# A change to a kernel

A Trainium2 kernel in raw Bass. Each change is traced through the code before it is run; then its result is given, and at the end why.

## The inputs

The reference program's inputs, by name, type and shape:

~~~text
x: float32 [2, 256, 64, 64]
L0_conv_gn_scale: float32 [256]
L0_conv_gn_bias: float32 [256]
L0_conv_w_qkv: float32 [768, 256]
L0_conv_b_qkv: float32 [768]
L0_conv_w_proj: float32 [256, 256]
L0_conv_b_proj: float32 [256]
L1_conv_bn1_g: float32 [256]
L1_conv_bn1_b: float32 [256]
L1_conv_qkv_dw: float32 [256, 1, 3, 3]
L1_conv_qkv_pw: float32 [768, 256]
L1_conv_rel_table: float32 [961, 8]
L1_conv_nq_g: float32 [8, 32]
L1_conv_nq_b: float32 [8, 32]
L1_conv_nk_g: float32 [8, 32]
L1_conv_nk_b: float32 [8, 32]
L1_conv_out_dw: float32 [256, 1, 3, 3]
L1_conv_out_pw: float32 [256, 256]
L1_conv_bn2_g: float32 [256]
L1_conv_bn2_b: float32 [256]
L1_conv_mlp_w: float32 [256, 256]
L2_conv_Wq: float32 [128, 256]
L2_conv_bq: float32 [128]
L2_conv_Wk: float32 [128, 256]
L2_conv_bk: float32 [128]
L2_conv_Wv: float32 [128, 256]
L2_conv_bv: float32 [128]
L2_conv_Wcat: float32 [1, 256]
L2_conv_Wexp: float32 [256, 128]
L2_conv_bexp: float32 [256]
L3_conv_gamma: float32 [256]
L3_conv_beta: float32 [256]
~~~

## The kernel

This version passes the check below. Parts that the changes do not touch are left out, as marked.

~~~python
from contextlib import ExitStack
import concourse.bass as bass
from concourse import mybir
F32 = mybir.dt.float32
BF16 = mybir.dt.bfloat16
U32 = mybir.dt.uint32
ALU = mybir.AluOpType
ACT = mybir.ActivationFunctionType
AX = mybir.AxisListType
ds = bass.ds
P = 128
B, C, IMG = 2, 256, 64
HW = IMG * IMG
KT = C // P
TB = 512
NTB = HW // TB
# ... lines 17 to 26 left out
SUBS = TB // P
# ... lines 28 to 48 left out
assert max(PROJ_SLOTS) < TURN_SLOT
HEADS1, RS = 8, 16
D1 = C // HEADS1
NKEY = RS * RS
JT = NKEY // P
REP = IMG // RS
TABLE = 2 * RS - 1
# ... lines 56 to 63 stand in the diff
PERIOD = 5
PERIOD_ROWS = int(PERIOD * RATIO)
GROUPS = RS // PERIOD
assert PERIOD_ROWS == PERIOD * RATIO and GROUPS * PERIOD + 1 == RS and GROUPS * PERIOD_ROWS + 1 == IMG
E2 = C // 2
NSEL = C // 32
EPS_L3 = 1e-5
BIAS_RUN = (RS - 1) * TABLE + RS + (P // RS) * TABLE
# ... lines 72 to 82 left out
def build(nc, x, w_qkv_t, w_proj_t, vectors, w1_t, w_out_t, mlp_t, k_norm, rel_table, w2_qk, w2_v_t, w2_exp_t, out):
    ctx = ExitStack()
    with ctx:
        def sb(name, shape, dt=F32):
            return ctx.enter_context(nc.sbuf_tensor(name, shape, dt))
        def sem(name):
            return ctx.enter_context(nc.semaphore(name))
        X = sb("X", [P, B, KT, HW])
        vec = sb("vec", [P, NVEC])
        ident = sb("ident", [P, P])
        ones = sb("ones", [P, P])
        mean8 = sb("mean8", [P, P])
        mean32 = sb("mean32", [P, P])
        first_stats = sb("first_stats", [P, KT, NTB, 6])
        eps = sb("eps", [P, 2])
        def col(name, k=0, n=1):
            return vec[:, VEC[name] + k:VEC[name] + k + n]
# ... lines 100 to 119 left out
        late = carver(0, ARENA_WORDS)
# ... lines 121 to 148 left out
        max_cols = early([P, SUBS, LO_ROW + 1], BF16)
        ident_bf = early([P, P], BF16)
        H = late([P, KT, PAD, PAD])
# ... lines 152 to 161 stand in the diff
        q_mean = late([P, KT, HEADS1])
        rows_n, part_n = KT * RS * IMG, KT * (PERIOD - 1) * GROUPS * IMG
        shared = late([P, rows_n + part_n])
# ... lines 165 to 190 stand in the diff
        c2 = late([P, 4])
        relu_h = carve(KT * TB, "k", "n", k=KT)
        xsum = late([P, B, KT, NTB])
# ... lines 194 to 216 left out
        bank = [st[0][:, 0, :], st[0][:, 1, :], st[1][:, 0, :], st[1][:, 1, :], mx[0][:, :], mx[1][:, :],
                pvo[:, :], misc[:, :]]
# ... lines 219 to 261 left out
        o_norm_ready = sem("o_norm_ready")
        proj_ready = sem("proj_ready")
        y_added = sem("y_added")
# ... lines 265 to 270 stand in the diff
        var1_ready = sem("var1_ready")
        sd1_ready = sem("sd1_ready")
        affine1_ready = sem("affine1_ready")
        border_ready = sem("border_ready")
        diag_ready = sem("diag_ready")
# ... lines 276 to 278 left out
        conv_taken = sem("conv_taken")
        conv_step = sem("conv_step")
        zi_ready = sem("zi_ready")
        kv_ready = sem("kv_ready")
        v_got = sem("v_got")
        k_var_ready = sem("k_var_ready")
        k_sd_ready = sem("k_sd_ready")
        kn_ready = sem("kn_ready")
        kk_ready = sem("kk_ready")
        kvm_ready = sem("kvm_ready")
        kvc_ready = sem("kvc_ready")
# ... lines 290 to 300 stand in the diff
        x_added = sem("x_added")
        mlp_in = sem("mlp_in")
        mlp_ready = sem("mlp_ready")
# ... lines 304 to 331 left out
        def pvs(g, j):
            return g * NPAIR + (j + 1 + NBUF)
        def pool_summed(g, j):
# ... lines 335 to 344 stand in the diff
        @block.sync
        def _(sp):
            sp.dma_start(vec[:, :], vectors).then_inc(weights_loaded, 16)
            for b in range(B):
                for k in range(KT):
                    sp.dma_start(X[:, b, k, :], x_t[b, :, k, :]).then_inc(x_loaded[b], 16)
                if b == 0:
                    sp.dma_start(wqkv[:, :, :], w_qkv_t.rearrange("(k p) o -> p k o", p=P)).then_inc(weights_loaded, 16)
                    sp.dma_start(wproj[:, :, :], w_proj_t.rearrange("(k p) o -> p k o", p=P)).then_inc(weights_loaded, 16)
                    for half in range(2):
# ... lines 355 to 365 stand in the diff
                    src = bass.AP(first.tensor, first.offset, [[1, RS], [TABLE * TABLE, HEADS1], [1, BIAS_RUN]])
                    sp.dma_start(table[r * RS:(r + 1) * RS, :, 0:BIAS_RUN], src).then_inc(table_loaded, 16)
            def store_out():
                for b in range(B):
                    for k in range(KT):
                        sp.wait_ge(out_ready[k], b + 1)
                        sp.dma_start(out_t[b, :, k, :], X[:, b, k, :]).then_inc(stored, 16)
                sp.wait_ge(stored, 16 * B * KT)
# ... lines 374 to 379 stand in the diff
            pool.memset(eps[:, 0:1], EPS_BN).then_inc(consts_ready, 1)
            pool.memset(eps[:, 1:2], EPS_LN).then_inc(consts_ready, 1)
            pool.memset(ones[:, :], 1.0).then_inc(consts_ready, 1)
            pool.memset(ident[:, :], 0.0).then_inc(pool_chain, 1)
            pool.memset(mean8[:, :], 1.0 / GROUP0).then_inc(pool_chain, 1)
            pool.memset(mean32[:, :], 1.0 / 32).then_inc(pool_chain, 1)
            pool.wait_ge(pool_chain, 3)
            pool.affine_select(out=ident[:, :], in_=ident[:, :], compare_op=ALU.not_equal, fill=1.0,
                               base=0, pattern=[[-1, P]], channel_multiplier=1).then_inc(ident_ready, 1)
            chain = 3
            for m, n in ((mean8, GROUP0), (mean32, 32)):
                blocks = m[:, :].rearrange("p (a c) -> p a c", c=n)
                pool.affine_select(out=blocks, in_=blocks, compare_op=ALU.is_ge, fill=0.0, base=0,
                                   pattern=[[-n, P // n], [0, n]], channel_multiplier=1).then_inc(pool_chain, 1)
                chain += 1
                pool.wait_ge(pool_chain, chain)
                pool.affine_select(out=blocks, in_=blocks, compare_op=ALU.is_ge, fill=0.0, base=n - 1,
                                   pattern=[[n, P // n], [0, n]], channel_multiplier=-1).then_inc(consts_ready, 1)
            def later_constants():
# ... lines 399 to 409 stand in the diff
                for j in range(1, POOL_PAIRS):
                    pool.wait_ge(exp_done, exps(g, j))
                    if j == 1:
                        pool.wait_ge(pool_total_ready, g + 1)
                        pool.tensor_tensor(acc_pool[:, :, :], prob[:, 0, :, :], prob[:, 1, :, :],
                                           ALU.add).then_inc(pool_sums, 2)
                    else:
                        pool.wait_ge(pool_sums, pool_summed(g, j - 1))
                        pool.tensor_tensor(acc_pool[:, :, :], acc_pool[:, :, :], prob[:, j % NBUF, :, :],
                                           ALU.add).then_inc(pool_sums, 1)
                pool.wait_ge(pool_sums, pool_summed(g, POOL_PAIRS - 1))
                pool.tensor_tensor(pool_total[:, :], acc_pool[:, 0, :], acc_pool[:, 1, :],
                                   ALU.add).then_inc(pool_total_ready, 1)
# ... lines 423 to 436 left out
            pool.memset(H[:, :, :, :], 0.0).then_inc(border_ready, 1)
            later_constants()
        @block.scalar
        def _(act):
            def attention_layer():
                def prepare(hh, tail):
# ... lines 443 to 446 left out
                    for i in range(NTB):
                        cols = slice(i * TB, (i + 1) * TB)
                        act.wait_ge(qk_ready, hh * NTB + (i + 1))
                        for dst, half in ((q_hh[q, cols], q), (k_hl[k, cols], k)):
                            act.activation(dst, st[i // 2 % 2][half, i % 2, :], ACT.Identity,
                                           bias=b_head[half, 0:1]).then_inc(hi_done, 1)
                        act.wait_ge(hi_done, (hh * NTB + i) * PARTS + 2)
                        for dst, src in ((q_hh[k, cols], q_hh[q, cols]), (k_h1[k, cols], k_hl[k, cols])):
                            act.activation(dst, src, ACT.Copy).then_inc(hi_done, 1)
                        act.wait_ge(v_ready, hh * NTB + (i + 1))
                        act.activation(v_sb[:, SUBS * i:SUBS * (i + 1), :],
                                       pvo[:, 0:SUBS * DH].rearrange("p (s d) -> p s d", d=DH),
                                       ACT.Copy).then_inc(v_copied, 1)
# ... lines 460 to 463 left out
                def copy_out(g):
                    act.wait_ge(pv_done, pvs(g, NPAIR - 1))
                    act.activation(o_raw[:, :], pvo[:, :], ACT.Copy).then_inc(o_copied, 1)
                def step(g, tb, tail, turn):
                    for j in range(NPAIR):
# ... lines 469 to 474 left out
                        act.activation(prob[:, j % NBUF, :, :], st[j % 2][:, :, :], ACT.Exp,
                                       scale=SCALE0).then_inc(exp_done, 1)
# ... lines 477 to 480 left out
                def steps(hh):
# ... lines 482 to 487 left out
                act.sem_inc(o_copied, 1)
                for b in range(B):
                    act.wait_ge(group_var_ready, b + 1)
                    act.activation(gn[:, 3, :], misc[:, 4:4 + KT], ACT.Sqrt, bias=eps[:, 0:1]).then_inc(sd_ready, 1)
# ... lines 492 to 497 left out
            def later_layers():
                def sqrt_of(dst, src, e):
                    return act.activation(dst, src, ACT.Sqrt, bias=eps[:, e:e + 1])
                def fill_h(b):
                    if b > 0:
                        act.wait_ge(conv_step, conv_steps(2 * b, 0))
                        act.wait_ge(conv_part, convs(2 * b, 0))
                    for k in range(KT):
# ... lines 506 to 530 stand in the diff
                    act.wait_ge(affine1_ready, 1)
# ... lines 532 to 539 stand in the diff
                    with act.Fori(0, NTB) as i:
                        n = (i + b * NTB) * KT
                        act.wait_ge(mlp_ready, n + KT)
                        for k in range(KT):
                            act.activation(relu_h[:, k, :], X[:, b, k, ds(i * TB, TB)], ACT.Relu,
                                           scale=bn[:, 2, k:k + 1], bias=bn[:, 3, k:k + 1]).then_inc(mlp_in, 1)
                def gates(b):
                    for i in range(NTB):
# ... lines 548 to 551 left out
                        act.activation(s_relu[:, :], bank[n % 2][:, :], ACT.Relu, bias=c2[:, 1:2]).then_inc(s_relu_ready, 1)
# ... lines 553 to 558 left out
                def layer23():
# ... lines 560 to 567 left out
                    sqrt_of(st3[:, 3, :, :], st3[:, 2, :, :], 0).then_inc(sd3_ready, 1)
                    act.wait_ge(affine3_ready, 1)
                    for b in range(B):
                        act.activation(X[:, b, 0, :], X[:, b, 0, :], ACT.Identity, scale=st3[:, 4, 0, b:b + 1],
                                       bias=st3[:, 5, 0, b:b + 1]).then_inc(out_ready[0], 1)
# ... lines 573 to 577 left out
        def _(dve):
            def attention_layer():
# ... lines 580 to 584 left out
                dve.sem_inc(mx_free, 2)
                dve.sem_inc(dve_sums, DVE_PAIRS)
                dve.sem_inc(y_added, KT)
# ... lines 588 to 593 left out
                dve.tensor_copy(ident_bf[:, :], ident[:, :]).then_inc(consts_ready, 1)
                def group_norm(b):
# ... lines 596 to 613 left out
                    dve.tensor_tensor(gn[:, 4, :], gn[:, 4, :], gn[:, 1, :], ALU.add).then_inc(ch_spread_ready, 1)
# ... lines 615 to 622 left out
                    dve.tensor_tensor(b_v[:, :], misc[:, 16:16 + KT], col("b_v", 0, KT), ALU.add).then_inc(bv_ready, 1)
                    dve.wait_ge(out_bias_ready, b + 1)
                    dve.tensor_tensor(b_out[:, :], misc[:, 24:24 + KT], col("b_proj", 0, KT), ALU.add).then_inc(b_out_ready, 1)
# ... lines 626 to 685 left out
                def invert(g):
                    dve.wait_ge(total_turned, g + 1)
                    dve.reciprocal(inv_cols[:, :], misc[:, 0:SUBS]).then_inc(inv_ready, 1)
# ... lines 689 to 692 left out
                def add_out(g, tb, m, to):
                    dve.wait_ge(proj_ready, g * KT + (m + 1))
                    y = Y[:, m, ds(tb * TB, TB)]
                    dve.tensor_tensor(to[:, m, ds(tb * TB, TB)], misc[:, :], y, ALU.add).then_inc(y_added, 1)
# ... lines 697 to 715 left out
                def steps(hh, to, spare=None):
# ... lines 717 to 739 left out
                for b in range(B):
# ... lines 741 to 751 left out
                    dve.sem_inc(layer0_done, 1)
                    dve.wait_ge(layer0_done, b + 1)
            def later_layers():
                chain1 = [0]
                def link1(ins):
                    chain1[0] += 1
                    ins.then_inc(dve1_chain, 1)
                    dve.wait_ge(dve1_chain, chain1[0])
                def batch_stats(g, beta, n):
# ... lines 761 to 777 left out
                    dve.tensor_tensor(bn[:, 3, :], col(beta, 0, KT), bn[:, 1, :], ALU.subtract).then_inc(affine1_ready, 1)
                def centre_wq():
                    for k in range(KT):
                        w = w1[:, k, 0:C].rearrange("p (h d) -> p h d", d=D1)
                        link1(dve.tensor_reduce(q_mean[:, k, :], w, AX.X, ALU.add))
                        link1(dve.tensor_scalar(q_mean[:, k, :], q_mean[:, k, :], 1.0 / D1, None, ALU.mult))
                        dve.tensor_tensor(w, w, q_mean[:, k, :].unsqueeze(2).broadcast_to([P, HEADS1, D1]),
                                          ALU.subtract).then_inc(wq1_ready, 1)
                def convolve(n, name, after=None):
# ... lines 787 to 808 stand in the diff
                            blk(i)
                    else:
                        blk(0)
                        with dve.Fori(1, NTB) as i:
# ... lines 813 to 815 left out
                def downsample(b):
                    dve.wait_ge(conv_step, conv_steps(2 * b + 1, 0))
                    if b > 0:
                        dve.wait_ge(kv_ready, b * JT)
# ... lines 820 to 823 left out
                    for k in range(KT):
                        src = Z[:, k, :].rearrange("p (r c) -> p r c", c=IMG)
                        dst = rows_i[:, k, :, :]
# ... lines 827 to 832 left out
                    for k in range(KT):
                        src = Z[:, k, :].rearrange("p (r c) -> p r c", c=IMG)
                        dst = rows_i[:, k, :, :]
# ... lines 836 to 841 left out
                    for k in range(KT):
                        src = rows_i[:, k, :, :]
                        dst = zi[:, k, :].rearrange("p (r c) -> p r c", c=RS)
# ... lines 845 to 850 left out
                    for k in range(KT):
                        src = rows_i[:, k, :, :]
                        dst = zi[:, k, :].rearrange("p (r c) -> p r c", c=RS)
                        for r, (w0, _, i0) in enumerate(weights):
                            tmp = part_i[:, k, r, 0:RS * GROUPS].rearrange("p (r g) -> p r g", g=GROUPS)
                            last = dve.scalar_tensor_tensor(
                                dst[:, :, r + 1:r + 2 + (GROUPS - 1) * PERIOD:PERIOD],
                                src[:, :, i0:i0 + 1 + (GROUPS - 1) * PERIOD_ROWS:PERIOD_ROWS], w0, tmp, ALU.mult, ALU.add)
                    link1(last)
                    for k in range(KT):
                        last = dve.tensor_copy(z_rev[:, k, :], zi[:, k, ::-1])
                    last.then_inc(zi_ready, 1)
                def keys(b):
                    def per_head(a):
# ... lines 865 to 910 stand in the diff
                        n = (i + b * NTB) * KT
                        for m in range(KT):
                            dve.wait_ge(pw_ready, n + (m + 1))
                            xx = X[:, b, m, ds(i * TB, TB)]
                            dve.tensor_tensor(xx, bank[2 + m][:, :], xx, ALU.add).then_inc(x_added, 1)
# ... lines 916 to 934 stand in the diff
                    batch_stats("bn2_g", "bn2_b", 2)
                def layer2_weights():
                    dve.wait_ge(l2_a, 1)
                    link1(dve.tensor_copy(u_col[:, :], bank[6][:, 0:KT]))
                    for k in range(KT):
                        dve.tensor_scalar(u_all[:, k, :], ones[:, :], u_col[:, k:k + 1], None, ALU.mult)
                    dve.tensor_scalar(b2all[:, 0, :], ones[:, :], col("bq"), None, ALU.mult)
                    dve.tensor_scalar(b2all[:, 1, :], ones[:, :], col("bk"), None, ALU.mult).then_inc(l2_b, 1)
# ... lines 943 to 945 left out
                    dve.tensor_scalar(c2[:, 0:1], col("bv"), float(HW), None, ALU.mult).then_inc(l2_b, 1)
# ... lines 947 to 955 left out
                def mixing(b):
# ... lines 957 to 964 left out
                    dve.tensor_tensor(v_sum[:, b:b + 1], bank[7][:, 0:1], c2[:, 0:1], ALU.add).then_inc(mix_a, 1)
# ... lines 966 to 980 left out
                def layer3():
# ... lines 982 to 990 left out
                    for b in range(B):
# ... lines 992 to 998 left out
                        for m in range(KT):
# ... lines 1000 to 1002 left out
                            else:
                                last = dve.scalar_tensor_tensor(cos[:, m, :], bank[6 + m][:, 0:C], st3[:, 0, m, b:b + 1],
                                                                cos[:, m, :], ALU.mult, ALU.add)
# ... lines 1006 to 1009 left out
                    link1(last)
                    for m in range(KT):
# ... lines 1012 to 1018 stand in the diff
                    for m in range(KT):
                        last = dve.max_index(top_i[:, m, :], top[:, m, :], cos[:, m, :])
                    link1(last)
                    link1(dve.tensor_copy(top_f[:, :, :], top_i[:, :, :]))
# ... lines 1023 to 1045 left out
                    dve.tensor_tensor(st3[:, 2, :, :], sq, st3[:, 5, :, :], ALU.subtract).then_inc(var3_ready, 1)
# ... lines 1047 to 1056 left out
                    for b in range(B):
                        dve.tensor_scalar(X[:, b, 1, :], X[:, b, 1, :], st3[:, 4, 1, b:b + 1], st3[:, 5, 1, b:b + 1],
                                          ALU.mult, ALU.add).then_inc(out_ready[1], 1)
# ... lines 1060 to 1071 left out
        def _(pe):
            def attention_layer():
                pe.wait_ge(consts_ready, CONSTS)
                pe.wait_ge(weights_loaded, 16 * 5)
                pe.sem_inc(pv_done, NBUF)
# ... lines 1077 to 1141 left out
                def unit(g, tb, u):
                    pe.wait_ge(mx_free, g * UNITS + (u + 1))
                    keys = slice(u // SUBS * TB, (u // SUBS + 1) * TB)
# ... lines 1145 to 1152 left out
                def scores(g, tb, j):
                    cols = ds(tb * TB, TB)
                    for c in range(2):
                        keys = slice((2 * j + c) * P, (2 * j + c + 1) * P)
# ... lines 1157 to 1209 left out
                def steps(hh):
# ... lines 1211 to 1222 left out
                for b in range(B):
                    group_norm(b)
                    prepare(b, b * NH, tail=False)
                    with pe.Fori(0, NH - 1) as h:
                        steps(h + b * NH)
                        prepare(b, h + (b * NH + 1), tail=True)
                    steps(b * NH + NH - 1)
                    tail_alone((b + 1) * NH * NTB - 1)
            def later_layers():
# ... lines 1232 to 1250 stand in the diff
                                             vv[:, j, m * P:(m + 1) * P], start=(j == 0), stop=(j == JT - 1))
# ... lines 1252 to 1258 stand in the diff
                        for h4 in range(P // D1):
                            h = m * (P // D1) + h4
                            for j in range(JT):
                                start = j * (P // RS) * TABLE
                                rhs = table[:, h, start:start + RS * TABLE].rearrange("p (r c) -> p r c", c=TABLE)[:, :, 0:RS]
                                last = pe.matmul(bank[4 + m][h4 * D1:(h4 + 1) * D1, 0:NKEY], vv[:, j, h * D1:(h + 1) * D1],
# ... lines 1265 to 1291 stand in the diff
                            last = pe.matmul(bank[2 + m][:, :], w_out[:, k, m * P:(m + 1) * P], Z[:, k, ds(i * TB, TB)],
                                             start=(k == 0), stop=(k == KT - 1))
# ... lines 1294 to 1307 stand in the diff
                            taps(2 * b + 1, 1, i)
                            pointwise(b, i + (-1))
                        pointwise(b, NTB - 1)
                def layer2_weights():
                    for k in range(KT):
                        pe.matmul(bank[6][:, k:k + 1], w2q[:, 0, k * P:(k + 1) * P], col("wq_c"), start=True, stop=False)
# ... lines 1314 to 1365 left out
                def layer3():
# ... lines 1367 to 1384 left out
                    for d in range(KT):
                        for m in range(KT):
                            last = pe.transpose(bank[d][:, m * P:(m + 1) * P], pick[:, m, d * P:(d + 1) * P], ident[:, :])
                        last.then_inc(pick_turned, 1)
                    pe.wait_ge(pick_t_ready, KT)
                    for m in range(KT):
                        for d in range(KT):
                            last = pe.matmul(bank[2][:, m * 4:m * 4 + 4], pick_t[:, d, m * P:(m + 1) * P],
# ... lines 1393 to 1399 stand in the diff
                for b in range(B):
                    mixing(b)
                    for i in range(NTB):
# ... lines 1403 to 1406 left out
def kernel(**inputs):
# ... lines 1408 to 1413 left out
    def taps(w):
# ... lines 1415 to 1433 left out
    w1 = g["L1_conv_qkv_pw"].reshape(3, C, C)[:, by_head].reshape(3 * C, C)
# ... lines 1435 to 1453 left out
~~~

## The check

Each version is built for the chip and then run in the instruction-level simulator with its race detector on. The run must end, and the outputs must be finite and agree with the reference within bounds. A version can fail by a data race, a semaphore race, a deadlock, NaN or inf, wrong values, a read of memory that it has not written, or a refusal by the build. The simulator fills memory that was never written with NaN and refuses most reads of bytes that still belong to an earlier tile. The race detector takes semaphore waits and drains, with what follows from them, as order. Queue order serves between TensorE's matmuls and transposes, except in the row-tile case below; on another engine it does not order a compute instruction's write after an earlier compute instruction's read, whatever the distance. It also counts as data races, when nothing orders them, two engines on one PSUM bank and 32-partition quadrant, reads included; two matmuls from different row tiles of one tiling mode into one bank and quadrant; and two Pool instructions in which different Q7 cores both read or both write the same 16 partitions, the cores being counted from each operand's start partition. A wait on an engine's compute instruction covers its earlier compute instructions. Most reads of SBUF or PSUM bytes last written under another tensor's name are refused, padding included.

## Change 1, to the kernel above

~~~diff
--- before.py
+++ after.py
@@ -56,8 +56,11 @@
 ROWS = TB // IMG
 PAD = IMG + 2
 TAPS = [(dy, dx) for dy in range(3) for dx in range(3)]
-PE_TAPS = 3
-DVE_TAPS = len(TAPS) - PE_TAPS
+PE_TAPS = (4, 3)
+VAR_ROWS = 64
+TILE_HEADS = P // D1
+assert NTB * TILE_HEADS <= VAR_ROWS
+KV_AT = 4
 EPS_BN = 1e-5
 EPS_LN = 1e-6
 RATIO = (IMG - 1) / (RS - 1)
@@ -152,10 +155,9 @@
         Z = late([P, KT, HW])
         w1 = late([P, KT, 3 * C])
         w_out = late([P, KT, C])
-        w_mlp = late([P, KT, C])
         k_gb = late([P, 2, C])
         table = late([P, HEADS1, BIAS_RUN + TABLE - RS])
-        diag = late([P, 2, KT, PE_TAPS, P])
+        diag = [late([P, KT, taps, P]) for taps in PE_TAPS]
         stats1 = late([P, KT, B, NTB, 6])
         mv1 = late([P, KT, 2])
         bn = late([P, 4, KT])
@@ -165,26 +167,31 @@
         rows_i = shared[:, 0:rows_n].rearrange("p (k r c) -> p k r c", k=KT, r=RS)
         part_i = shared[:, rows_n:].rearrange("p (k r c) -> p k r c", k=KT, r=PERIOD - 1)
         zi = late([P, KT, NKEY])
-        z_rev = late([P, KT, NKEY])
-        kn = late([P, JT, C])
+        z_rev = shared[:, 0:KT * NKEY].rearrange("p (k n) -> p k n", k=KT)
+        kn = shared[:, KT * NKEY:KT * NKEY + JT * C].rearrange("p (j c) -> p j c", j=JT)
+        k_sq = shared[:, KT * NKEY + JT * C:KT * NKEY + 2 * JT * C].rearrange("p (j c) -> p j c", j=JT)
+        o_part = shared[:, 0:2 * KT * TB].rearrange("p (a k n) -> p a k n", a=2, k=KT)
+        q_rs = shared[:, 2 * KT * TB:2 * KT * TB + TB]
+        q_sd = shared[:, 2 * KT * TB + TB:2 * KT * TB + 2 * TB]
         vv = late([P, JT, C])
-        k_sq = shared[:, 0:C]
-        k_st = late([P, 4, HEADS1])
+        k_st = late([P, 4, JT, HEADS1])
         kv = late([P, KT, P])
         kvg = late([P, KT, P])
         kv_c = late([P, KT])
         bias_v = late([P, KT, NKEY])
-        q_sq = shared[:, 0:1 * KT * TB].rearrange("p (k n) -> p k n", k=KT)
-        q_rs = shared[:, 1 * KT * TB:2 * KT * TB].rearrange("p (k n) -> p k n", k=KT)
-        q_n = shared[:, 2 * KT * TB:3 * KT * TB].rearrange("p (k n) -> p k n", k=KT)
+        q_sq = late([P, KT, TB])
+        var_cols = late([P, (NTB - 1) * TILE_HEADS + VAR_ROWS])
+        head_of = late([P, NTB * P])
         spare, used = Z[:, :, :].rearrange("p k n -> p (k n)"), [0]
         def carve(n, *names, **sizes):
             used[0] += n
             part = spare[:, used[0] - n:used[0]]
             return part.rearrange(f"p ({' '.join(names)}) -> p {' '.join(names)}", **sizes) if names else part
-        w2q = late([P, 2, C])
-        w2v = late([P, KT, E2])
-        w2e = late([P, C])
+        table_words = table[:, :, :].rearrange("p h n -> p (h n)")
+        w_mlp = table_words[:, 0:KT * C].rearrange("p (k c) -> p k c", k=KT)
+        w2q = table_words[:, KT * C:(KT + 2) * C].rearrange("p (k c) -> p k c", k=2)
+        w2v = table_words[:, (KT + 2) * C:(KT + 3) * C].rearrange("p (k c) -> p k c", k=KT)
+        w2e = table_words[:, (KT + 3) * C:(KT + 4) * C]
         u_all = carve(KT * P, "k", "c", k=KT)
         u_col = late([P, KT])
         b2all = carve(2 * P, "k", "c", k=2)
@@ -265,6 +272,7 @@
         layer0_done = sem("layer0_done")
         early_stats = sem("early_stats")
         weights1_loaded = sem("weights1_loaded")
+        weights2_loaded = sem("weights2_loaded")
         table_loaded = sem("table_loaded")
         pool1_chain = sem("pool1_chain")
         dve1_chain = sem("dve1_chain")
@@ -290,11 +298,14 @@
         bias_part = sem("bias_part")
         bias_v_ready = sem("bias_v_ready")
         q_ready = sem("q_ready")
+        q_kept = sem("q_kept")
         q_sq_ready = sem("q_sq_ready")
-        q_var_ready = sem("q_var_ready")
-        q_ln_done = sem("q_ln_done")
+        q_var_part = sem("q_var_part")
+        q_sd_ready = sem("q_sd_ready")
         q_rs_ready = sem("q_rs_ready")
-        q_n_ready = sem("q_n_ready")
+        q_rs_spread = sem("q_rs_spread")
+        q_rs_copied = sem("q_rs_copied")
+        o_scaled = sem("o_scaled")
         o_ready = sem("o_ready")
         o_placed = sem("o_placed")
         pw_ready = sem("pw_ready")
@@ -335,10 +346,13 @@
             return g * POOL_PAIRS + (POOL_PAIRS + j + 1)
         def dve_summed(g, j):
             return g * DVE_PAIRS + (DVE_PAIRS + j + 1)
+        CONSTS1 = KT * sum(PE_TAPS) + TILE_HEADS + KT + 1
         def convs(n, i):
             return (i + n * NTB) * KT
+        def dve_steps(n):
+            return KT * (len(TAPS) - PE_TAPS[n % 2] - 1)
         def conv_steps(n, i):
-            return (i + n * NTB) * (KT * (DVE_TAPS - 1))
+            return i * dve_steps(n) + NTB * sum(dve_steps(c) for c in range(n))
         x_t = x.rearrange("b (k p) h w -> b p k (h w)", p=P)
         out_t = out.rearrange("b (k p) h w -> b p k (h w)", p=P)
         block = ctx.enter_context(nc.Block())
@@ -355,11 +369,15 @@
                         sp.dma_start(wproj2[half * DH:(half + 1) * DH, :, :],
                                      w_proj_t.rearrange("(h d) o -> d h o", d=DH)).then_inc(weights_loaded, 16)
             def load_weights():
-                for dst, src in ((w1, w1_t), (w_out, w_out_t), (w_mlp, mlp_t), (w2v, w2_v_t)):
+                for dst, src in ((w1, w1_t), (w_out, w_out_t)):
                     sp.dma_start(dst[:, :, :], src.rearrange("(k p) o -> p k o", p=P)).then_inc(weights1_loaded, 16)
                 sp.dma_start(k_gb[:, :, :], k_norm).then_inc(weights1_loaded, 16)
-                sp.dma_start(w2q[:, :, :], w2_qk).then_inc(weights1_loaded, 16)
-                sp.dma_start(w2e[:, :], w2_exp_t).then_inc(weights1_loaded, 16)
+            def load_late_weights():
+                sp.wait_ge(bias_part, B * KT)
+                for dst, src in ((w_mlp, mlp_t), (w2v, w2_v_t)):
+                    sp.dma_start(dst[:, :, :], src.rearrange("(k p) o -> p k o", p=P)).then_inc(weights2_loaded, 16)
+                sp.dma_start(w2q[:, :, :], w2_qk).then_inc(weights2_loaded, 16)
+                sp.dma_start(w2e[:, :], w2_exp_t).then_inc(weights2_loaded, 16)
             def load_table():
                 for r in range(P // RS):
                     first = rel_table[:, r * TABLE:r * TABLE + BIAS_RUN]
@@ -374,6 +392,7 @@
             sp.wait_ge(layer0_done, B)
             load_weights()
             load_table()
+            load_late_weights()
             store_out()
         @block.gpsimd
         def _(pool):
@@ -399,11 +418,25 @@
                 pool.wait_ge(consts_ready, CONSTS)
                 for n, name in enumerate(("dw1", "dw2")):
                     for k in range(KT):
-                        for t in range(PE_TAPS):
-                            pool.tensor_scalar(diag[:, n, k, t, :], ident[:, :], col(name, k * 9 + t), 0.0,
+                        for t in range(PE_TAPS[n]):
+                            pool.tensor_scalar(diag[n][:, k, t, :], ident[:, :], col(name, k * 9 + t), 0.0,
                                                ALU.mult, ALU.add).then_inc(diag_ready, 1)
                 pool.iota(count[:, :], pattern=[[1, C]], base=0, channel_multiplier=0,
                           allow_small_or_imprecise_dtypes=True).then_inc(diag_ready, 1)
+                row0 = (NTB - 1) * TILE_HEADS
+                pool.memset(var_cols[:, :], 0.0).then_inc(pool1_chain, 1)
+                pool.memset(head_of[:, :], 1.0).then_inc(pool1_chain, 1)
+                pool.wait_ge(pool1_chain, 2)
+                for h in range(TILE_HEADS):
+                    pool.tensor_copy(var_cols[:, row0 + h:row0 + h + 1], mean32[:, h * D1:h * D1 + 1])\
+                        .then_inc(diag_ready, 1)
+                for half in range(KT):
+                    rows = head_of[half * VAR_ROWS:(half + 1) * VAR_ROWS, :]
+                    pool.affine_select(out=rows, in_=rows, compare_op=ALU.is_ge, fill=0.0, base=0,
+                                       pattern=[[1, NTB * P]], channel_multiplier=-D1).then_inc(pool1_chain, 1)
+                    pool.wait_ge(pool1_chain, 3 + half)
+                    pool.affine_select(out=rows, in_=rows, compare_op=ALU.is_ge, fill=0.0, base=D1 - 1,
+                                       pattern=[[-1, NTB * P]], channel_multiplier=D1).then_inc(diag_ready, 1)
             pool.sem_inc(pool_sums, POOL_PAIRS)
             pool.sem_inc(pool_total_ready, 1)
             def sums(g):
@@ -506,25 +539,34 @@
                         act.activation(H[:, k, 1:1 + IMG, 1:1 + IMG],
                                        X[:, b, k, :].rearrange("p (r c) -> p r c", c=IMG), ACT.Identity,
                                        scale=bn[:, 2, k:k + 1], bias=bn[:, 3, k:k + 1]).then_inc(h_ready, 1)
-                def keys(b):
-                    for j in range(JT):
-                        act.wait_ge(kv_ready, b * JT + j + 1)
-                        act.activation(vv[:, j, :], bank[4 + j][:, C:2 * C], ACT.Copy).then_inc(v_got, 1)
-                    for j in range(JT):
-                        act.wait_ge(k_var_ready, b * JT + j + 1)
-                        sqrt_of(k_st[:, 2, :], k_st[:, 1, :], 1).then_inc(k_sd_ready, 1)
-                def queries(b):
-                    with act.Fori(0, NTB) as i:
-                        n = (i + b * NTB) * KT
+                def keys_and_queries(b):
+                    act.wait_ge(conv_step, conv_steps(2 * b + 1, 0))
+                    for i in range(NTB):
+                        n = (b * NTB + i) * KT
                         for m in range(KT):
-                            act.wait_ge(q_ready, n + (m + 1))
-                            act.activation(q_sq[:, m, :], bank[m][:, :], ACT.Square).then_inc(q_sq_ready, 1)
+                            act.wait_ge(q_ready, n + m + 1)
+                            q_bank = bank[i % 2 * 2 + m][:, :]
+                            act.activation(H[:, m, 1 + i * ROWS:1 + (i + 1) * ROWS, 1:1 + IMG],
+                                           q_bank.rearrange("p (r c) -> p r c", c=IMG), ACT.Copy).then_inc(q_kept, 1)
+                            if i > 0:
+                                act.wait_ge(q_var_part, n - KT + m + 1)
+                            act.activation(q_sq[:, m, :], q_bank, ACT.Square).then_inc(q_sq_ready, 1)
+                        if i == KV_AT:
+                            for j in range(JT):
+                                act.wait_ge(kv_ready, b * JT + j + 1)
+                                act.activation(vv[:, j, :], bank[4 + j][:, C:2 * C], ACT.Copy).then_inc(v_got, 1)
+                    act.wait_ge(k_var_ready, b + 1)
+                    sqrt_of(k_st[:, 2, :, :], k_st[:, 1, :, :], 1).then_inc(k_sd_ready, 1)
+                    act.wait_ge(q_var_part, (b + 1) * NTB * KT)
+                    sqrt_of(q_sd[:, :], bank[7][:, :], 1).then_inc(q_sd_ready, 1)
+                def outputs(b):
+                    for i in range(NTB):
+                        n = (b * NTB + i) * KT
                         for m in range(KT):
-                            act.wait_ge(q_var_ready, n + (m + 1))
-                            act.activation(q_rs[:, m, :], bank[2 + m][:, :], ACT.Ln, bias=eps[:, 1:2])\
-                                .then_inc(q_ln_done, 1)
-                            act.wait_ge(q_ln_done, n + (m + 1))
-                            act.activation(q_rs[:, m, :], q_rs[:, m, :], ACT.Exp, scale=-0.5).then_inc(q_rs_ready, 1)
+                            act.wait_ge(q_rs_spread, n + m + 1)
+                            if i >= 2:
+                                act.wait_ge(o_placed, n - KT + m + 1)
+                            act.activation(o_part[:, i % 2, m, :], bank[m][:, :], ACT.Copy).then_inc(q_rs_copied, 1)
                 def layer1():
                     act.wait_ge(var1_ready, 1)
                     sqrt_of(bn[:, 0, :], mv1[:, :, 1], 0).then_inc(sd1_ready, 1)
@@ -532,8 +574,8 @@
                     act.wait_ge(border_ready, 1)
                     for b in range(B):
                         fill_h(b)
-                        keys(b)
-                        queries(b)
+                        keys_and_queries(b)
+                        outputs(b)
                     act.wait_ge(var1_ready, 2)
                     sqrt_of(bn[:, 0, :], mv1[:, :, 1], 0).then_inc(sd1_ready, 1)
                 def mlp(b):
@@ -787,22 +829,23 @@
                     out_of = Z
                     def blk(i):
                         steps = conv_steps(n, i)
-                        for t in range(PE_TAPS, 9):
+                        first = PE_TAPS[n % 2]
+                        for t in range(first, 9):
                             dy, dx = TAPS[t]
                             for k in range(KT):
                                 src = H[:, k, ds(i * ROWS + dy, ROWS), dx:dx + IMG]
                                 dst = out_of[:, k, ds(i * TB, TB)].rearrange("p (r c) -> p r c", c=IMG)
                                 w = col(name, k * 9 + t)
-                                if t == PE_TAPS:
+                                if t == first:
                                     dve.wait_ge(conv_part, convs(n, i) + (k + 1))
                                     part = bank[k][:, :].rearrange("p (r c) -> p r c", c=IMG)
                                     dve.scalar_tensor_tensor(dst, src, w, part, ALU.mult, ALU.add)\
                                         .then_inc(conv_taken, 1)
                                 else:
-                                    if t == PE_TAPS + 1:
+                                    if t == first + 1:
                                         dve.wait_ge(conv_taken, convs(n, i) + (k + 1 + KT))
                                     else:
-                                        dve.wait_ge(conv_step, steps + ((t - PE_TAPS - 2) * KT + k + 1))
+                                        dve.wait_ge(conv_step, steps + ((t - first - 2) * KT + k + 1))
                                     dve.scalar_tensor_tensor(dst, src, w, dst, ALU.mult, ALU.add).then_inc(conv_step, 1)
                     if after is None:
                         with dve.Fori(0, NTB) as i:
@@ -865,46 +908,62 @@
                         return a.rearrange("p (h d) -> p h d", d=D1)
                     def spread(a):
                         return a.unsqueeze(2).broadcast_to([P, HEADS1, D1])
+                    heads = "p j (h d) -> p j h d"
+                    dve.wait_ge(v_got, (b + 1) * JT)
                     for j in range(JT):
-                        dve.wait_ge(v_got, b * JT + j + 1)
-                        k_in = bank[4 + j][:, 0:C]
-                        link1(dve.tensor_reduce(k_st[:, 0, :], per_head(k_in), AX.X, ALU.add))
-                        link1(dve.tensor_scalar(k_st[:, 0, :], k_st[:, 0, :], 1.0 / D1, None, ALU.mult))
-                        link1(dve.tensor_tensor(per_head(kn[:, j, :]), per_head(k_in), spread(k_st[:, 0, :]), ALU.subtract))
-                        link1(dve.tensor_tensor(k_sq[:, :], kn[:, j, :], kn[:, j, :], ALU.mult))
-                        link1(dve.tensor_reduce(k_st[:, 1, :], per_head(k_sq[:, :]), AX.X, ALU.add))
-                        dve.tensor_scalar(k_st[:, 1, :], k_st[:, 1, :], 1.0 / D1, None, ALU.mult).then_inc(k_var_ready, 1)
-                        dve.wait_ge(k_sd_ready, b * JT + j + 1)
-                        link1(dve.reciprocal(k_st[:, 3, :], k_st[:, 2, :]))
-                        link1(dve.tensor_tensor(per_head(kn[:, j, :]), per_head(kn[:, j, :]), spread(k_st[:, 3, :]), ALU.mult))
-                        link1(dve.tensor_tensor(kn[:, j, :], kn[:, j, :], k_gb[:, 0, :], ALU.mult))
-                        dve.tensor_tensor(kn[:, j, :], kn[:, j, :], k_gb[:, 1, :], ALU.add).then_inc(kn_ready, 1)
+                        last = dve.tensor_reduce(k_st[:, 0, j, :], per_head(bank[4 + j][:, 0:C]), AX.X, ALU.add)
+                    link1(last)
+                    link1(dve.tensor_scalar(k_st[:, 0, :, :], k_st[:, 0, :, :], 1.0 / D1, None, ALU.mult))
+                    for j in range(JT):
+                        last = dve.tensor_tensor(per_head(kn[:, j, :]), per_head(bank[4 + j][:, 0:C]), spread(k_st[:, 0, j, :]),
+                                                 ALU.subtract)
+                    link1(last)
+                    link1(dve.tensor_tensor(k_sq[:, :, :], kn[:, :, :], kn[:, :, :], ALU.mult))
+                    link1(dve.tensor_reduce(k_st[:, 1, :, :], k_sq[:, :, :].rearrange(heads, d=D1), AX.X, ALU.add))
+                    dve.tensor_scalar(k_st[:, 1, :, :], k_st[:, 1, :, :], 1.0 / D1, None, ALU.mult).then_inc(k_var_ready, 1)
+                    dve.wait_ge(k_sd_ready, b + 1)
+                    link1(dve.reciprocal(k_st[:, 3, :, :], k_st[:, 2, :, :]))
+                    for j in range(JT):
+                        last = dve.tensor_tensor(per_head(kn[:, j, :]), per_head(kn[:, j, :]), spread(k_st[:, 3, j, :]), ALU.mult)
+                    link1(last)
+                    for j in range(JT):
+                        last = dve.tensor_tensor(kn[:, j, :], kn[:, j, :], k_gb[:, 0, :], ALU.mult)
+                    link1(last)
+                    for j in range(JT):
+                        last = dve.tensor_tensor(kn[:, j, :], kn[:, j, :], k_gb[:, 1, :], ALU.add)
+                    last.then_inc(kn_ready, 1)
                     for m in range(KT):
                         dve.wait_ge(kk_ready, b * KT + m + 1)
                         link1(dve.tensor_tensor(kv[:, m, :], bank[6][:, m * P:(m + 1) * P], mean32[:, :], ALU.mult))
                         dve.tensor_scalar(kvg[:, m, :], kv[:, m, :], col("nq_g", m), None, ALU.mult).then_inc(kvm_ready, 1)
+                    dve.wait_ge(q_sd_ready, b + 1)
+                    dve.reciprocal(q_rs[:, :], q_sd[:, :]).then_inc(q_rs_ready, 1)
                     dve.wait_ge(kvc_ready, b + 1)
-                    link1(dve.tensor_copy(kv_c[:, :], bank[7][:, 0:KT]))
+                    link1(dve.tensor_copy(kv_c[:, :], bank[6][:, C:C + KT]))
                     for m in range(KT):
                         dve.wait_ge(bias_part, b * KT + m + 1)
                         dve.tensor_scalar(bias_v[:, m, :], bank[4 + m][:, 0:NKEY], 1.0 / D1, kv_c[:, m:m + 1],
                                           ALU.mult, ALU.add).then_inc(bias_v_ready, 1)
                     dve.wait_ge(bias_v_ready, (b + 1) * KT)
-                def queries(b):
-                    with dve.Fori(0, NTB) as i:
-                        n = (i + b * NTB) * KT
+                def outputs(b):
+                    for i in range(NTB):
+                        n = (b * NTB + i) * KT
                         for m in range(KT):
-                            dve.wait_ge(q_rs_ready, n + (m + 1))
-                            dve.tensor_tensor(q_n[:, m, :], bank[m][:, :], q_rs[:, m, :], ALU.mult).then_inc(q_n_ready, 1)
+                            dve.wait_ge(q_rs_copied, n + m + 1)
+                            dve.wait_ge(o_ready, n + m + 1)
+                            dve.tensor_tensor(o_part[:, i % 2, m, :], bank[4 + i % 2 * 2 + m][:, :], o_part[:, i % 2, m, :],
+                                              ALU.mult).then_inc(o_scaled, 1)
                         for m in range(KT):
-                            dve.wait_ge(o_ready, n + (m + 1))
+                            dve.wait_ge(o_scaled, n + m + 1)
                             for r in range(ROWS // REP):
-                                cells = bias_v[:, m, ds((i * (ROWS // REP) + r) * RS, RS)]
-                                half = slice(r * REP * IMG, (r + 1) * REP * IMG)
+                                cell = (i * (ROWS // REP) + r) * RS
+                                row = 1 + i * ROWS + r * REP
                                 last = dve.tensor_tensor(
-                                    H[:, m, ds(i * ROWS + (1 + r * REP), REP), 1:1 + IMG].rearrange("p r (a c) -> p r a c", c=REP),
-                                    bank[4 + m][:, half].rearrange("p (r a c) -> p r a c", a=RS, c=REP),
-                                    cells.unsqueeze(1).unsqueeze(3).broadcast_to([P, REP, RS, REP]), ALU.add)
+                                    H[:, m, row:row + REP, 1:1 + IMG].rearrange("p r (a c) -> p r a c", c=REP),
+                                    o_part[:, i % 2, m, r * REP * IMG:(r + 1) * REP * IMG]
+                                    .rearrange("p (r a c) -> p r a c", a=RS, c=REP),
+                                    bias_v[:, m, cell:cell + RS].unsqueeze(1).unsqueeze(3).broadcast_to([P, REP, RS, REP]),
+                                    ALU.add)
                             last.then_inc(o_placed, 1)
                 def add_attention(b):
                     def f(i):
@@ -916,19 +975,18 @@
                     return f
                 def layer1():
                     dve.sem_inc(conv_taken, KT)
-                    dve.sem_inc(q_n_ready, KT)
                     dve.sem_inc(mlp_added, KT)
                     dve.sem_inc(x_added, KT)
                     dve.sem_inc(o_placed, KT)
                     batch_stats("bn1_g", "bn1_b", 1)
-                    dve.wait_ge(weights1_loaded, 16 * 7)
+                    dve.wait_ge(weights1_loaded, 16 * 3)
                     centre_wq()
                     for b in range(B):
                         dve.wait_ge(h_ready, (b + 1) * KT)
                         convolve(2 * b, "dw1")
                         downsample(b)
                         keys(b)
-                        queries(b)
+                        outputs(b)
                         dve.wait_ge(o_placed, (b + 1) * NTB * KT + KT)
                         convolve(2 * b + 1, "dw2", add_attention(b))
                     dve.wait_ge(x_added, B * NTB * KT + KT)
@@ -1012,7 +1070,7 @@
                         last = dve.scalar_tensor_tensor(cos[:, m, :], gram_s[:, m, :], -1.0, gram_s[:, m, :],
                                                         ALU.mult, ALU.min)
                     link1(last)
-                    dve.wait_ge(diag_ready, 2 * KT * PE_TAPS + 1)
+                    dve.wait_ge(diag_ready, CONSTS1)
                     for m in range(KT):
                         last = dve.max(top[:, m, :], cos[:, m, :])
                     link1(last)
@@ -1232,19 +1290,40 @@
                 def taps(n, name_i, i):
                     for k in range(KT):
                         pe.wait_ge(conv_taken, convs(n, i) + (k + 1))
-                        for t in range(PE_TAPS):
+                        for t in range(PE_TAPS[name_i]):
                             dy, dx = TAPS[t]
-                            last = pe.matmul(bank[k][:, :], diag[:, name_i, k, t, :],
+                            last = pe.matmul(bank[k][:, :], diag[name_i][:, k, t, :],
                                              H[:, k, ds(i * ROWS + dy, ROWS), dx:dx + IMG],
-                                             start=(t == 0), stop=(t == PE_TAPS - 1))
+                                             start=(t == 0), stop=(t == PE_TAPS[name_i] - 1))
                         last.then_inc(conv_part, 1)
+                def queries(b):
+                    pe.wait_ge(conv_step, conv_steps(2 * b + 1, 0))
+                    for i in range(NTB + 1):
+                        n = (b * NTB + i) * KT
+                        if i < NTB:
+                            if i >= 2:
+                                pe.wait_ge(q_sq_ready, n - KT)
+                            for m in range(KT):
+                                for k in range(KT):
+                                    last = pe.matmul(bank[i % 2 * 2 + m][:, :], w1[:, k, m * P:(m + 1) * P],
+                                                     Z[:, k, i * TB:(i + 1) * TB], start=(k == 0), stop=(k == KT - 1))
+                                last.then_inc(q_ready, 1)
+                        if i == KV_AT:
+                            pe.wait_ge(zi_ready, b + 1)
+                            for j in range(JT):
+                                for k in range(KT):
+                                    last = pe.matmul(bank[4 + j][:, :], z_rev[:, k, j * P:(j + 1) * P], w1[:, k, C:3 * C],
+                                                     start=(k == 0), stop=(k == KT - 1))
+                                last.then_inc(kv_ready, 1)
+                        if i > 0:
+                            pe.wait_ge(q_sq_ready, n)
+                            first = (NTB - i) * TILE_HEADS
+                            for m in range(KT):
+                                last = pe.matmul(bank[7][m * VAR_ROWS:(m + 1) * VAR_ROWS, :], var_cols[:, first:first + VAR_ROWS],
+                                                 q_sq[:, m, :], start=(i == 1), stop=(i == NTB))
+                                last.then_inc(q_var_part, 1)
                 def keys(b):
-                    pe.wait_ge(zi_ready, b + 1)
-                    for j in range(JT):
-                        for k in range(KT):
-                            last = pe.matmul(bank[4 + j][:, :], z_rev[:, k, j * P:(j + 1) * P], w1[:, k, C:3 * C], start=(k == 0), stop=(k == KT - 1))
-                        last.then_inc(kv_ready, 1)
-                    pe.wait_ge(kn_ready, (b + 1) * JT)
+                    pe.wait_ge(kn_ready, b + 1)
                     for m in range(KT):
                         for j in range(JT):
                             last = pe.matmul(bank[6][:, m * P:(m + 1) * P], kn[:, j, m * P:(m + 1) * P],
@@ -1252,7 +1331,7 @@
                     last.then_inc(kk_ready, KT)
                     pe.wait_ge(kvm_ready, (b + 1) * KT)
                     for m in range(KT):
-                        last = pe.matmul(bank[7][:, m:m + 1], kv[:, m, :], col("nq_b", m), start=True, stop=True)
+                        last = pe.matmul(bank[6][:, C + m:C + m + 1], kv[:, m, :], col("nq_b", m), start=True, stop=True)
                     last.then_inc(kvc_ready, 1)
                     pe.wait_ge(table_loaded, 16 * (P // RS))
                     for m in range(KT):
@@ -1265,27 +1344,25 @@
                                                  rhs, start=(j == 0), stop=(j == JT - 1), tile_position=(0, h4 * D1))
                         last.then_inc(bias_part, 1)
                     pe.wait_ge(bias_v_ready, (b + 1) * KT)
-                def queries(b):
-                    with pe.Fori(0, NTB) as i:
-                        n = (i + b * NTB) * KT
-                        pe.wait_ge(q_n_ready, n + KT)
+                def outputs(b):
+                    pe.wait_ge(q_rs_ready, b + 1)
+                    for i in range(NTB):
+                        n = (b * NTB + i) * KT
                         for m in range(KT):
-                            for k in range(KT):
-                                last = pe.matmul(bank[m][:, :], w1[:, k, m * P:(m + 1) * P], Z[:, k, ds(i * TB, TB)],
-                                                 start=(k == 0), stop=(k == KT - 1))
-                            last.then_inc(q_ready, 1)
+                            half = slice(m * VAR_ROWS, (m + 1) * VAR_ROWS)
+                            if i > 0:
+                                pe.wait_ge(q_rs_copied, n - KT + m + 1)
+                            pe.matmul(bank[m][:, :], head_of[half, i * P:(i + 1) * P], q_rs[half, :],
+                                      start=True, stop=True).then_inc(q_rs_spread, 1)
+                        if i >= 2:
+                            pe.wait_ge(o_scaled, n - KT)
                         for m in range(KT):
-                            pe.wait_ge(q_sq_ready, n + (m + 1))
-                            pe.matmul(bank[2 + m][:, :], mean32[:, :], q_sq[:, m, :], start=True, stop=True)\
-                                .then_inc(q_var_ready, 1)
-                        for m in range(KT):
-                            pe.wait_ge(q_n_ready, n + (m + 1 + KT))
-                            pe.wait_ge(o_placed, n + (m + 1))
-                            pe.matmul(bank[4 + m][:, :], kvg[:, m, :], q_n[:, m, :], start=True, stop=True)\
-                                .then_inc(o_ready, 1)
+                            pe.matmul(bank[4 + i % 2 * 2 + m][:, :], kvg[:, m, :],
+                                      H[:, m, 1 + i * ROWS:1 + (i + 1) * ROWS, 1:1 + IMG],
+                                      start=True, stop=True).then_inc(o_ready, 1)
                 def pointwise(b, i):
                     n = (i + b * NTB) * KT
-                    pe.wait_ge(conv_step, conv_steps(2 * b + 1, i) + KT * (DVE_TAPS - 1))
+                    pe.wait_ge(conv_step, conv_steps(2 * b + 1, i) + dve_steps(1))
                     for m in range(KT):
                         pe.wait_ge(x_added, n + (m + 1))
                         for k in range(KT):
@@ -1294,14 +1371,16 @@
                         last.then_inc(pw_ready, 1)
                 def layer1():
                     pe.sem_inc(mlp_ready, KT)
-                    pe.wait_ge(diag_ready, 2 * KT * PE_TAPS + 1)
+                    pe.wait_ge(diag_ready, CONSTS1)
                     pe.wait_ge(wq1_ready, KT)
                     for b in range(B):
                         pe.wait_ge(h_ready, (b + 1) * KT)
                         with pe.Fori(0, NTB) as i:
                             taps(2 * b, 0, i)
+                        queries(b)
                         keys(b)
-                        queries(b)
+                        pe.wait_ge(q_kept, (b + 1) * NTB * KT)
+                        outputs(b)
                         pe.wait_ge(o_placed, (b + 1) * NTB * KT + KT)
                         taps(2 * b + 1, 1, 0)
                         with pe.Fori(1, NTB) as i:
@@ -1393,7 +1472,7 @@
                                              tot3[:, d, :, :].rearrange("p q b -> p (q b)"), start=(d == 0), stop=(d == KT - 1))
                     last.then_inc(group_sums, 1)
                 layer1()
-                pe.wait_ge(weights1_loaded, 16 * 7)
+                pe.wait_ge(weights2_loaded, 16 * 4)
                 layer2_weights()
                 for b in range(B):
                     mlp(b)
~~~

### Trace

1. The hunks in order.
 - Constants: `PE_TAPS = (4, 3)`, `VAR_ROWS = 64`, `TILE_HEADS = 4`, `KV_AT = 4`.
 - Arena: `w_mlp`, `w2q`, `w2v`, `w2e` become views of `table`. `diag` becomes a list. `z_rev`, `kn`, `k_sq`, `o_part`, `q_rs`, `q_sd` are now views of `shared`. `q_sq`, `var_cols`, `head_of` are new carves, and `k_st` gains a JT axis.
 - Semaphores: `weights2_loaded`, `q_kept`, `q_var_part`, `q_sd_ready`, `q_rs_spread`, `q_rs_copied`, `o_scaled` are added; the Ln/`q_n` ones go.
 - Counts: `CONSTS1`, `dve_steps`, `conv_steps`.
 - SP: `load_late_weights`.
 - Pool: builds `var_cols` and `head_of`.
 - ACT: `keys_and_queries` and `outputs`.
 - DVE: `blk`, batched `keys`, `outputs`, and the seeds and waits of `layer1`.
 - PE: `taps`, `queries` on banks 0-3, 4-5 and 7, `keys` with `kv_c` in bank 6, `outputs` on banks 0-1 and 4-7, and the waits.

2. Space. The arena loses `z_rev` 512, `kn` 512, `w_mlp` 512, `w2q` 512, `w2v` 256 and `w2e` 256, or 2560 words. It gains 256 (`diag`, 1536 to 1792), 32 (`k_st`), 1024 + 92 + 1024. The net is -132 words. `table` has 8 × 744 = 5952 words and its views end at 6 × 256 = 1536. `shared` has 2048 + 1536 = 3584 words; `q_sd` ends at 3072.

3. Convolution counts. `dve_steps(0)` = 2 × 4 = 8 and `dve_steps(1)` = 2 × 5 = 10. `conv_steps` gives 0, 64, 144, 208 for n = 0..3 at i = 0. In dw1, `first` = 4, so t = 5..8 give 4 × 2 increments per block, which agrees. At t = 6 the wait is `steps + k + 1`, met by t = 5 on the same k. `pointwise` waits for the block's 10. PE stops at `t == PE_TAPS[name_i] - 1`, the same split.

4. Pool constants. `diag_ready` receives 14 + 1 + 4 + 2 = 21, and `CONSTS1` = 2 × 7 + 4 + 2 + 1 = 21. Could `affine_select` on partitions 64-127, whose cores count from 64, collide with the full-height `memset` or `tensor_copy`? The memsets are covered by `pool.wait_ge(pool1_chain, 2)`. The copies precede the first select of half 0, and `wait_ge(pool1_chain, 3)` covers them before half 1 starts. The second select of half 0 touches other partitions. Any other user of `pool1_chain` would be in lines left out.

5. Values of the masks. In loop i, `first = (8 - i) * 4`, so column 28 + h lands in output row 4(i-1) + h: i = 1 gives rows 0-3, i = 4 gives 12-15, i = 8 gives 28-31. `head_of` keeps row r where 32r <= col <= 32r + 31, with the partition counted within the operand. For block i and channel c this selects r = 4i + c // 32, which matches. Rows 32-63 of each half hold zero variance, so `q_sd` is sqrt(eps) there and the reciprocal is finite; `head_of` is 0 in those rows.

6. Variance accumulation in bank 7. The halves m = 0 and m = 1 are partitions 0-63 and 64-127. Does the `start` of m = 1 clear the bits of m = 0? The Trainium skill's PSUM page puts the cleared region at the bank times the quadrants written, so quadrants 2-3 only. Later matmuls with `start=False` accumulate in each half, and the `kv` matmuls between them use banks 4 and 5. ACT reads bank 7 after `q_var_part` reaches 16(b+1).

7. PE and ACT in `queries`.
 - i = 0 writes banks 0-1 after `conv_step` 64, past DVE's reads of the taps. i = 1 writes banks 2-3.
 - i = 2 waits for `q_sq_ready` 2, which covers both reads of banks 0-1, `q_kept` included.
 - ACT at i = 1 waits for `q_var_part` m+1, raised by PE in its loop i = 1 after `q_sq_ready` 2. No cycle appears.
 - At i = 4 PE waits for `zi_ready`, which DVE reaches with no ACT work of this phase. It then raises variances up to 8, which ACT's block 4 squares need. ACT copies V afterwards.
 - At i = 5 PE needs `q_sq_ready` 8 and then 10, both from squares ahead of the V copies.
 - At i = 8 the wait is 16. For b = 1, `conv_step` 208 also covers the pointwise reads of banks 2-3 and DVE's reads of banks 4-7.

8. Q in `H`. ACT's writes follow `conv_step` 64 or 208, after all DVE reads of dw1 and, through `conv_part`, all PE taps. PE waits for all `q_kept` before `outputs`. DVE overwrites block i after `o_ready` n+m+1, the matmul that read it. Borders stay zero.

9. The views of `shared`.
 - `z_rev` 0-512 overlays `rows_i`; `link1(last)` closes the last reads of `rows_i` before the copy.
 - `kn` 512-1024 and `k_sq` 1024-1536 follow on DVE, clear of the 0-512 that PE reads.
 - ACT writes `q_sd` 2560-3072 over `part_i` after `k_var_ready`, past the downsampling.
 - `o_part` 0-2048 overlays `kn`: ACT waits for `q_rs_spread`, a PE increment after the `kk` matmuls. DVE's accesses to `kn` end before `kn_ready`.
 - Downsampling for b = 1 follows `o_placed` 18, which covers DVE's reads of `o_part`. PE's last read of `q_rs` reaches DVE through `q_rs_copied`.

10. DVE keys. It waits for `v_got` 2(b+1), so ACT is off banks 4 and 5 before DVE reads them. Each dependent group ends in `link1(last)`, whose wait covers both j. `kn_ready` rises once per b and PE waits for b+1. The `kv_c` matmuls into bank 6 columns 256-257 follow `kvm_ready`, after DVE's reads of that bank. The bias matmuls in banks 4-5 follow `kn_ready`.

11. Outputs.
 - Spread matmuls use row tiles 0-63 into bank 0 and 64-127 into bank 1, so two half-height tiles never share a bank. Earlier full-height writes there are separated by ACT's reads and `q_kept`. Each reuse waits for `q_rs_copied` n-KT+m+1.
 - i = 0 uses banks 4-5 after `bias_v_ready`. i = 1 uses 6-7: bank 7's reader is covered by `q_rs_ready`, bank 6's `kv_c` copy by `bias_v_ready`.
 - i = 2 waits for `o_scaled` 2; i = 7 waits for 12, block 5.
 - Is ACT's reuse of `o_part` one block early? At i = 2, b = 0 the wait is 4 - 2 + m + 1 = m + 3. `o_placed` starts at KT = 2 by `sem_inc`, so block 0, half m, gives exactly m + 3. It is exact.
 - `kvg` is block diagonal per head, so scaling the product by the head's 1/sd equals scaling q first.

12. Late weights. SP waits for `bias_part` 4, the last read of `table` by PE for both images, before overwriting it. Four DMAs give 64, matching `weights2_loaded, 16 * 4`. The three early ones give 48, and PE gets `w1` and `w_out` through `wq1_ready`. Layer 2's visible DVE code starts behind `l2_a`, which PE raises after its wait.

13. Operands. `bank[6][:, :]` and `bank[7][:, :]` are used at 512 columns. The width of `pvo` is declared in lines left out; `misc` is already added to a TB-wide `Y`. Stationary and moving operands of the spread matmuls start on the same partition, and the output starts 0 and 64 of the variance matmuls are valid tile positions. No DMA or Pool access reaches PSUM.

14. No fault is found. The riskiest new access is ACT's rewrite of `o_part[:, i % 2, m, :]` over data DVE reads, closed by `act.wait_ge(o_placed, n - KT + m + 1)` with the seed of KT. Next is the reuse of `shared` for `kn` and `o_part`, closed by `q_rs_spread`. What remains uncertain is in unseen lines: other uses of `pool1_chain`, and the declaration of `pvo`. The forecast is that the version passes.

Verdict before the run: it passes the check (chance of passing: 83 in 100).

### Result

The version passed the check.

## Why change 1 passed

A near version failed with a data race:

~~~text
PsumBankConflict: PSUM bank conflict (core 0): DVE READ(st0) and the earlier PE WRITE(st0) both use PSUM bank 0, partitions 0-31, and nothing orders them: the earlier instruction is PE instruction #9830 and engine DVE is only synchronized with PE instructions through #9824.
Prior Instruction I-11047 :  PE Matmult out=[dt.float32@st0_set:[[1024, 128], [1, 512]]] in=[dt.float32@arena_set+12808:[[36128, 128], [1, 512]], dt.float32@arena_set+17672:[[36128, 128], [1, 128]]] start_tensor_calc=False stop_tensor_calc=True tile_size=(128, 128) tile_position=(0, 0)  update:S[q_ready]++1
[cut]
~~~

From that version to this one:

~~~diff
--- before.py
+++ after.py
@@ -1298,4 +1298,5 @@
                         last.then_inc(conv_part, 1)
                 def queries(b):
+                    pe.wait_ge(conv_step, conv_steps(2 * b + 1, 0))
                     for i in range(NTB + 1):
                         n = (b * NTB + i) * KT
~~~

The riskiest place is the handover from `taps(2 * b, 0, i)` to `queries(b)` on PE. Both use bank 0: DVE still reads the last tap partials there through `part = bank[k][:, :]`, while `queries` writes `bank[i % 2 * 2 + m]`, which is bank 0 at i = 0, m = 0.

In the kernel before the change, `keys(b)` ran first and waited for `zi_ready`, which DVE raises only after the convolution. Now `queries(b)` comes first, so its own line must do that work: `pe.wait_ge(conv_step, conv_steps(2 * b + 1, 0))`, 64 for b = 0 and 208 for b = 1. All steps of dw1, and the earlier DVE reads of the partials, lie behind it.

The near version lacks only this line. Its message names PE #9830, a matmul into `st0` with `update:S[q_ready]++1`, and a DVE read of bank 0 synchronized only through #9824. That likely is the k = 0 partial of the last tap block, four taps of k = 1 and two query matmuls earlier. The line also orders PE's reads of `Z` after DVE's writes.

The deciding rule is in the check's statement and the message: two engines on one bank and quadrant need an order. The Trainium skill's PSUM page agrees, calling the overlap a `PSUM_COLLISION`.

On a chip. No chip run of this version is shown, and a pass in the simulator leaves that open.

The trace in hindsight. The forecast was right. Step 7 decided it: "i = 0 writes banks 0-1 after `conv_step` 64, past DVE's reads of the taps", and the near run shows what happens without that wait. Step 3 supplied the counts 64 and 208, which recount correctly. Step 14 ranked the `o_part` rewrite and the reuse of `shared` as riskiest and passed over this wait, though step 7 had closed it. The pass settles, for the check, the open doubts about other uses of `pool1_chain` (step 4) and the left-out declaration of `pvo` (step 13).

To carry over. When a PE phase is moved ahead of the one whose wait used to shield it, find the other engine's last read of each PSUM bank the moved phase writes first, and check that the phase now carries its own wait with the right count.
